# A change to a kernel

A Trainium2 kernel in raw Bass. Each change is traced through the code before it is run; then its result is given, and at the end why.

## The inputs

From the reference program:

~~~python
kernel_name = 'mk_gnn_preln_d1_gnn_r32_4bff94'
_drawn_inputs = setup_inputs
def setup_inputs(seed: int=0):
    np.random.seed(seed)
    _w = jnp.asarray
    def _rec_inputs():
        import jax
        import jax.numpy as jnp
        _gk = jax.random.key(seed)
        x = -1.686e-05 + 1 * jax.random.normal(jax.random.fold_in(_gk, 1), (3125, 160), jnp.float32)
        _s = jax.random.randint(jax.random.fold_in(_gk, 2), (25000,), 0, 3125, jnp.int32)
        _d = jax.random.randint(jax.random.fold_in(_gk, 3), (25000,), 0, 3125, jnp.int32)
        _loop = jnp.arange(3125, dtype=jnp.int32)
        src = jnp.concatenate([_s, _d, _loop])
        dst = jnp.concatenate([_d, _s, _loop])
        _o = jnp.argsort(dst, stable=True)
        src = src[_o]
        dst = dst[_o]
        edge_attr_4 = -0.000107899 + 1.00008 * jax.random.normal(jax.random.fold_in(_gk, 11), (53125, 4), jnp.float32)
        edge_attr_8 = jax.random.uniform(jax.random.fold_in(_gk, 12), (53125, 8), jnp.float32, 0.0, 1)
        return (x, src, dst, edge_attr_4, edge_attr_8)
    x, src, dst, edge_attr_4, edge_attr_8 = _rec_inputs()
    def _L0_gnn_setup():
        import jax, jax.numpy as jnp
        import numpy as np
        N = 50000
        E = 25000
        MUL0 = 64
        MUL1 = 32
        NB = 8
        HID = 64
        WNUM = MUL0 + MUL0 + MUL1 + MUL1
        D_IN = MUL0 + 3 * MUL1
        AVG_DEG = E / N
        key = jax.random.key(seed)
        ks = jax.random.split(key, 16)
        p = lambda i, s: jax.random.normal(ks[i], s, jnp.float32)
        return {'node_features': p(0, (N, D_IN)), 'edge_sh': p(1, (E, 4)), 'edge_embed': jax.random.uniform(ks[2], (E, NB), jnp.float32), 'W1_s': p(3, (MUL0, MUL0)), 'W1_v': p(4, (MUL1, MUL1)), 'fc_w1': p(5, (NB, HID)), 'fc_b1': jnp.zeros((HID,), jnp.float32), 'fc_w2': p(6, (HID, WNUM)) * 0.1, 'fc_b2': jnp.zeros((WNUM,), jnp.float32), 'W2_s': p(7, (96, 96)), 'W2_v': p(8, (96, MUL1)), 'Wsc_s': p(9, (MUL0, 96)), 'Wsc_v': p(10, (MUL1, MUL1)), 'edge_index': jax.random.randint(ks[11], (2, E), 0, N)}
    _L0_gnn_all = _L0_gnn_setup()
    _L0_gnn_in = {k: v for k, v in _L0_gnn_all.items() if k in ('W1_s', 'W1_v', 'fc_w1', 'fc_b1', 'fc_w2', 'fc_b2', 'W2_s', 'W2_v', 'Wsc_s', 'Wsc_v')}
    del _L0_gnn_all
    return {'x': x, 'src': src, 'dst': dst, 'edge_attr_4': edge_attr_4, 'edge_attr_8': edge_attr_8, 'L0_gnn_W1_s': _L0_gnn_in['W1_s'], 'L0_gnn_W1_v': _L0_gnn_in['W1_v'], 'L0_gnn_fc_w1': _L0_gnn_in['fc_w1'], 'L0_gnn_fc_b1': _L0_gnn_in['fc_b1'], 'L0_gnn_fc_w2': _L0_gnn_in['fc_w2'], 'L0_gnn_fc_b2': _L0_gnn_in['fc_b2'], 'L0_gnn_W2_s': _L0_gnn_in['W2_s'], 'L0_gnn_W2_v': _L0_gnn_in['W2_v'], 'L0_gnn_Wsc_s': _L0_gnn_in['Wsc_s'], 'L0_gnn_Wsc_v': _L0_gnn_in['Wsc_v']}
def setup_inputs(seed=0):
    import zlib
    import numpy as np
    out = dict(_drawn_inputs(seed))
    spreads = {'L0_gnn_fc_b1': (0.0, 0.1), 'L0_gnn_fc_b2': (0.0, 0.1)}
    factors = {}
    for name, (base, spread) in spreads.items():
        noise = np.random.default_rng([zlib.crc32(name.encode()), seed]).standard_normal(out[name].shape)
        drawn = base * np.exp(spread * noise) if base else spread * noise
        out[name] = jnp.asarray(drawn.astype(out[name].dtype))
    for name, factor in factors.items():
        out[name] = (out[name] * factor).astype(out[name].dtype)
    return out
~~~

## The kernel

This version passes the check below. Parts that the changes do not touch are left out, as marked.

~~~python
from contextlib import ExitStack
import concourse.bass as bass
from concourse import mybir
F32 = mybir.dt.float32
I32 = mybir.dt.int32
ALU = mybir.AluOpType
ACT = mybir.ActivationFunctionType
AX = mybir.AxisListType
N = 3125
E = 53125
D = 160
S0, V0, NC = 64, 32, 3
VD = V0 * NC
NB, HID, WN = 8, 64, 192
TE = 128
QT = 4
NQ = -(-E // (TE * QT))
NT = NQ * QT
EP = NT * TE
SLOTS = 4
NI = NQ // SLOTS
WIN = 12
AC = 4
NTN = 125
NN = N // NTN
WIDE = 112
G = 5
NG = NN // G
LEAD = 3
# ... lines 30 to 36 stand in the diff
HEAD_RAW = 3
assert NR % RG == 0
NS, ROWS = 6, 32
SLOW_FROM = NI - NS
NA, ACT_ROWS = 3, 18
ACT_FROM = NI - NA
LAST = E - (NT - 1) * TE
FETCHED = [((SLOW_FROM + m) * SLOTS + 1) * QT + QT - 1 for m in range(NS)] + [
    ((ACT_FROM + m) * SLOTS + 2) * QT + QT - 1 for m in range(NA)] + [NT - 1]
assert 0 < LAST <= ROWS and FETCHED[-1] == ((NI - 1) * SLOTS + SLOTS - 1) * QT + QT - 1
assert NI * SLOTS == NQ and NN * NTN == N and NG * G == NN and NI - LEAD == NN - 2
def build(nc, x, src_raw, src_t, src_q, dst_t, dst_q, sh_t, emb_t, w1s, w1v, fc1, fb1, fc2, fb2, w2s, w2v, wscs, wscv, out):
    ctx = ExitStack()
    with ctx:
        def sb(name, shape, dt=F32):
            return ctx.enter_context(nc.sbuf_tensor(name, shape, dt))
        def sem(name):
            return ctx.enter_context(nc.semaphore(name))
        x_flat = sb("x_sb", [NTN, NN * D])
        z_flat = sb("z_sb", [NTN, NN * D])
        hT_flat = sb("hT", [VD, NN * 2 * NTN])
# ... lines 58 to 65 stand in the diff
        emb = sb("emb", [128, SLOTS, 2 * TE])
        fb1_sb = sb("fb1_sb", [2 * HID, 1])
        fc2_sb = sb("fc2_sb", [2 * HID, 2, WN])
        fb2_sb = sb("fb2_sb", [128, WN])
        hid = sb("hid", [128, 2, 2, TE])
        src_sb = sb("src_sb", [128, NT], I32)
        raw_i = sb("raw_i", [128, NR], I32)
# ... lines 73 to 80 stand in the diff
        agg = sb("agg", [128, (N + WIN) * AC])
        ps = ctx.enter_context(nc.psum_tensor("ps", [128, 8, 512], F32))
        ident = sb("ident", [128, 128])
        w_tab = sb("w_tab", [VD, 128])
        eps = sb("eps", [128, 1])
        zero = sb("zero", [128, 1])
        slow = sb("slow", [128, NS + NA + 1, D])
        slow_i = sb("slow_i", [1, len(FETCHED) * TE], I32)
        raw_flat = sb("raw", [128, NR * D])
        raw = raw_flat.rearrange("p (r d) -> p r d", d=D)
# ... lines 91 to 94 left out
        table = nc.dram_tensor("table", [N, D], F32, kind="Internal").ap()
        agg_v = agg[:, 0:N * AC].rearrange("p (n c) -> p n c", c=AC)
        xv = x.rearrange("(t p) d -> p t d", p=NTN)
        tablev = table.rearrange("(t p) d -> p t d", p=NTN)
        def vec(ap):
            return ap.rearrange("p (m c) -> p c m", c=NC)
        tmp = ctx.enter_context(ExitStack())
        def sbt(name, shape, dt=F32):
            return tmp.enter_context(nc.sbuf_tensor(name, shape, dt))
# ... lines 104 to 117 left out
        spread = sbt("spread", [NQ, QT])
        qrow = sbt("qrow", [NQ, 1])
        early = sbt("early", [NQ, QT])
        most = sbt("most", [NQ, 1])
        widest = sbt("widest", [1, 1])
        s_x = [sem(f"s_x{g}") for g in range(NG)]
        s_raw = [sem(f"s_raw{g}") for g in range(NR // RG)]
        s_slow, s_src, s_rstat, s_rmv, s_rstd2, s_rinv = (sem("s_" + n) for n in ("slow", "src", "rstat", "rmv", "rstd2", "rinv"))
        s_idx, s_dq, s_wn, s_wo, s_oz = (sem("s_" + n) for n in ("idx", "dq", "wn", "wo", "oz"))
        s_pz, s_ident, s_iota, s_zero, s_cact, s_clear = (
            sem("s_" + n) for n in ("pz", "ident", "iota", "zero", "cact", "clear"))
        s_stat, s_std, s_rstd, s_z, s_hT, s_hTsb = (sem("s_" + n) for n in ("stat", "std", "rstd", "z", "hT", "hTsb"))
        s_tstat, s_rawi = sem("s_tstat"), sem("s_rawi")
        s_prod, s_sb, s_tabw, s_own, s_scaled, s_dve = (
            sem("s_" + n) for n in ("prod", "sb", "tabw", "own", "scaled", "dve"))
        s_mm, s_minb, s_row, s_base, s_spread, s_ones = (
            sem("s_" + n) for n in ("mm", "minb", "row", "base", "spread", "ones"))
        node_loads = [
            (w_s[0:S0, 0:S0], w1s), (w_s[0:S0, S0:], wscs),
            (w_v_in[:, 0, :], w1v.unsqueeze(1).broadcast_to([V0, NC, V0])),
            (w_v_in[:, 1, :], wscv.unsqueeze(1).broadcast_to([V0, NC, V0])),
        ]
        other_loads = [
# ... lines 141 to 147 stand in the diff
        def hT_ps(t):
            return ps[0:VD, t % 4, 0:2 * NTN].rearrange("p (a n) -> p a n", a=2)
        def prod_ps(t):
            return ps[0:NTN, 4 + (t // 2) % 3, 256 * (t % 2):256 * (t % 2) + S0 + 128]
        minb_ps, most_ps = ps[:, 7, 0:NT], ps[0:1, 3, 0:NQ]
        def pair_ps(k):
            return ps[0:NTN, 4 + k % 3, :].rearrange("p (t d) -> p t d", d=256)[:, :, 0:D]
        def node_sp(sp):
            sp.dma_start(raw_i[:, :], src_raw).then_inc(s_rawi, 16)
            for g in range(NG):
                for lo, hi in ((0, WIDE), (WIDE, NTN)):
                    sp.dma_start(x_sb[lo:hi, g * G:g * G + G, :], xv[lo:hi, g * G:g * G + G, :]).then_inc(s_x[g], 16)
# ... lines 160 to 162 left out
            for m, t in enumerate(FETCHED):
                sp.dma_start(slow_i[:, m * TE:m * TE + TE], src_q[t:t + 1, :]).then_inc(s_slow, 16)
            sp.dma_start(sh_sb[:, :, :], sh_t).then_inc(s_idx, 16)
            sp.wait_ge(s_oz, 1)
            for dst, w in other_loads:
                sp.dma_start(dst, w).then_inc(s_wo, 16)
            for t0, t1, pairs in stores:
                sp.wait_ge(s_sb, pairs)
                for lo, hi in ((0, WIDE), (WIDE, NTN)):
                    sp.dma_start(tablev[lo:hi, t0:t1, :], prod[lo:hi, t0:t1, :]).then_inc(s_tabw, 16)
            sp.wait_ge(s_spread, 1)
        def node_pool(pool):
            nc.gpsimd.memset(ident[:, :], 0.0).then_inc(s_ident, 1)
            pool.wait_ge(s_ident, 1)
            nc.gpsimd.affine_select(out=ident[:, :], in_=ident[:, :], compare_op=ALU.not_equal, fill=1.0, base=0,
                                    pattern=[[-1, 128]], channel_multiplier=1).then_inc(s_ident, 1)
            nc.gpsimd.iota(qrow[:, :], pattern=[[0, 1]], base=0, channel_multiplier=NTN,
# ... lines 180 to 186 stand in the diff
                           allow_small_or_imprecise_dtypes=True).then_inc(s_iota, 1)
            pool.wait_ge(s_rawi, 16)
            for r in range(NR):
                nc.gpsimd.indirect_dma_start(
                    raw[:, r, :], None, x,
                    bass.IndirectOffsetOnAxis(ap=raw_i[:, r:r + 1], axis=0)).then_inc(s_raw[r // RG], 16)
            pool.wait_ge(s_src, 16)
            pool.wait_ge(s_spread, 1)
        def node_act(act):
# ... lines 196 to 199 left out
            nc.scalar.copy(emb[:, :, :], zero[:, 0:1].unsqueeze(2).broadcast_to([128, SLOTS, 2 * TE]))
            act.wait_ge(s_own, 2)
            act.wait_ge(s_wn, 16 * len(node_loads))
            nc.scalar.activation(w_s[0:S0, :], w_s[0:S0, :], ACT.Copy, scale=S0 ** -0.5)
            for comp in range(NC):
                ins = nc.scalar.activation(w_tab[:, V0 * comp:V0 * (comp + 1)], w_v_in[:, 0, :], ACT.Copy,
                                           scale=own_c[:, comp:comp + 1])
            ins.then_inc(s_scaled, 1)
# ... lines 208 to 214 left out
            def clear(lo, hi):
                nc.scalar.copy(agg[:, lo:hi], zero[:, 0:1].broadcast_to([128, hi - lo])).then_inc(s_cact, 1)
# ... lines 217 to 238 left out
        def node_dve(dve):
            chain = [0]
            def link(ins):
                chain[0] += 1
                ins.then_inc(s_dve, 1)
# ... lines 244 to 248 left out
            def mean_and_variance(g):
                dve.wait_ge(s_tstat, g * G + G)
                for t in range(g * G, g * G + G):
                    ins = nc.vector.bn_aggr(meanvar[:, t, :], stats[:, t, :])
                ins.then_inc(s_stat, 1)
            def scale_and_bias(g):
# ... lines 255 to 257 left out
                nc.vector.scalar_tensor_tensor(nmr[:, sl], meanvar[:, sl, 0], -1.0, rstd[:, sl],
                                               ALU.mult, ALU.mult).then_inc(s_rstd, 1)
                dve.wait_ge(s_rstd, g + 1)
            def normalised(g):
                for t in range(g * G, g * G + G):
                    nc.vector.tensor_scalar(z_sb[:, t, :], x_sb[:, t, :], rstd[:, t:t + 1], nmr[:, t:t + 1],
                                            ALU.mult, ALU.add).then_inc(s_z, 1)
            def minima():
                dve.wait_ge(s_dq, 16)
                dve.wait_ge(s_iota, 1)
                nc.vector.tensor_reduce(dmax[:, :], dq[:, :, :], AX.X, ALU.max)
                link(nc.vector.tensor_reduce(dmin[:, :], dq[:, :, :], AX.X, ALU.min))
                link(nc.vector.scalar_tensor_tensor(early[:, :], dmin[:, :], -float(SLOTS),
                                                    qrow[:, :].broadcast_to([NQ, QT]), ALU.mult, ALU.add))
                nc.vector.tensor_tensor(spread[:, :], dmax[:, :], dmin[:, :], ALU.subtract)
                link(nc.vector.tensor_scalar(early[:, :], early[:, :], float(NTN * (SLOTS * (LEAD - 1) - 2)), float(WIN),
                                             ALU.is_gt, ALU.mult))
                link(nc.vector.tensor_tensor(spread[:, :], spread[:, :], early[:, :], ALU.add))
                nc.vector.tensor_tensor(diag[:, :, :], dmin[:, :].unsqueeze(1).broadcast_to([NQ, NQ, QT]),
                                        ident[0:NQ, 0:NQ].unsqueeze(2).broadcast_to([NQ, NQ, QT]), ALU.mult)
                nc.vector.tensor_reduce(most[:, :], spread[:, :], AX.X, ALU.max).then_inc(s_mm, 1)
            def output_weights():
                dve.wait_ge(s_wo, 16 * len(other_loads))
# ... lines 281 to 287 stand in the diff
                for r in range(g * RG, g * RG + RG):
                    nc.vector.bn_stats(raw_stats[:, r, :], raw[:, r, :]).then_inc(s_rstat, 1)
                dve.wait_ge(s_rstat, g * RG + RG)
                for r in range(g * RG, g * RG + RG):
                    ins = nc.vector.bn_aggr(raw_mv[:, r, :], raw_stats[:, r, :])
                ins.then_inc(s_rmv, 1)
            def raw_scale(g):
                sl = slice(g * RG, g * RG + RG)
                dve.wait_ge(s_rstd2, g + 1)
                nc.vector.reciprocal(raw_rstd[:, sl], raw_rstd[:, sl])
                nc.vector.tensor_copy(raw_mean[:, sl], raw_mv[:, sl, 0]).then_inc(s_rinv, 1)
            def windows():
                dve.wait_ge(s_idx, 32)
                dve.wait_ge(s_minb, 1)
                nc.vector.scalar_tensor_tensor(dstrel[:, 0:NT], dst_sb[:, :], float(WIN), minb_ps,
                                               ALU.add, ALU.subtract)
                nc.vector.tensor_scalar_add(base[:, :], minb_ps[0:1, :], -float(WIN)).then_inc(s_base, 1)
            def passes_needed():
                dve.wait_ge(s_row, 1)
                link(nc.vector.tensor_reduce(widest[:, :], most_ps, AX.X, ALU.max))
# ... lines 308 to 313 left out
            nc.vector.memset(ps[64:96, 0, 2 * TE:3 * TE], 0.0).then_inc(s_pz, 1)
# ... lines 315 to 317 left out
            nc.vector.memset(w_tab[:, V0 * NC:], 0.0).then_inc(s_own, 1)
# ... lines 319 to 344 left out
        def node_pe(pe):
# ... lines 346 to 371 left out
            nc.tensor.transpose(most_ps, most[:, :], ident[0:NQ, 0:NQ]).then_inc(s_row, 1)
# ... lines 373 to 377 left out
        gath = sb("gath", [128, SLOTS, QT, D])
        P = sb("P", [128, 2, QT, PC])
        hr = sb("hr", [128, D])
        hrT = sb("hrT", [VD, 2, TE])
        aggT = sb("aggT", [128, AC, NTN])
        hTt = sb("hTt", [VD, 2, NTN])
        gates = [sb(f"gates{k}", [NTN, V0]) for k in range(3)]
        xh = [sb(f"xh{k}", [NTN, D]) for k in range(3)]
        res = [sb(f"res{k}", [NTN, D]) for k in range(3)]
        p_emb = [sem(f"p_emb{h}") for h in range(SLOTS // 2)]
        p_gath = [sem(f"p_gath{u}") for u in range(SLOTS)]
        p_last = [sem(f"p_last{j}") for j in range(QT)]
        p_slow = [sem(f"p_slow{m}") for m in range(len(FETCHED))]
        p_hidps, p_hid, p_w, p_prod, p_S, p_out, p_agg, p_win = (
# ... lines 392 to 401 stand in the diff
        rawT_ps = ps[0:VD, 0, 2 * TE:4 * TE].rearrange("p (a n) -> p a n", a=2)
        raw_ps = ps[:, 0, 2 * TE:2 * TE + D]
        def landed(i, u):
            whole = (i + 1) * (16 * QT)
            if u == 1 and isinstance(i, int) and i >= SLOW_FROM:
                return whole - 16 * (i - SLOW_FROM + 1)
            if u == 2 and isinstance(i, int) and i >= ACT_FROM:
                return whole - 16 * (i - ACT_FROM + 1)
            if u < SLOTS - 1 or isinstance(i, int) and i < RAW_FROM:
# ... lines 411 to 414 left out
        def out_ps(u):
            return ps[:, 6 + u % 2, 0:QT * WIN * AC].rearrange("p (j n c) -> p j n c", j=QT, c=AC)
        def last_ps(j):
            lo = WIN * AC * (j % 2) * (j < 2)
            return ps[:, (2, 2, 3, 7)[j], lo:lo + WIN * AC].rearrange("p (n c) -> p n c", c=AC)
        o_ps = [ps[0:NTN, 7, 2 * TE:2 * TE + WN], ps[0:NTN, 1, 0:WN], ps[0:NTN, 0, 0:WN]]
        def of(t):
            return 0 if not isinstance(t, int) or t < NN - 2 else t - (NN - 3)
# ... lines 423 to 429 left out
        def passes():
            with nc.Block() as block:
                @block.sync
                def _(sp):
                    def embeddings(i, u):
                        q = i * SLOTS + u
                        if i > 0:
                            sp.wait_ge(p_hidps, q - SLOTS + 2)
                        sp.dma_start(emb[0:2 * NB, u:u + 2, :], emb_t[:, q * 2 * TE:(q + 2) * 2 * TE].rearrange(
                            "p (u e) -> p u e", u=2)).then_inc(p_emb[u // 2], 16)
                    def store(t):
                        sp.wait_ge(n_res, t + 1)
                        sp.dma_start(out[bass.ds(t * NTN, NTN), :], res[of(t)][:, :]).then_inc(n_out, 16)
                    def fetch(m, p, r):
                        sp.dma_start(slow[p:p + 1, m, :], table[bass.ds(r, 1), :]).then_inc(p_slow[m], 16)
# ... lines 445 to 474 left out
                def _(pool):
                    pool.wait_ge(s_tabw, TABLE_IN)
                    for q in range(NQ):
                        u = q % SLOTS
                        if q >= SLOTS:
                            pool.wait_ge(p_prod, q - SLOTS + 1)
                            pool.wait_ge(p_w, q - 1)
                        raw_tile = u == SLOTS - 1 and q // SLOTS >= RAW_FROM
                        slow_tile = u == 1 and q // SLOTS >= SLOW_FROM or u == 2 and q // SLOTS >= ACT_FROM
                        for j in range(QT - raw_tile - slow_tile):
                            t = q * QT + j
                            arrived = p_gath[u] if q < NQ - 1 else p_last[j]
                            nc.gpsimd.indirect_dma_start(
                                gath[:, u, j, :], None, table,
                                bass.IndirectOffsetOnAxis(ap=src_sb[:, t:t + 1], axis=0)).then_inc(arrived, 16)
                    for u in range(SLOTS):
                        pool.wait_ge(p_gath[u], landed(NI - 1 - u // (SLOTS - 1), u))
                    for j in range(QT - 1):
                        pool.wait_ge(p_last[j], 16)
                @block.scalar
                def _(act):
                    def node_columns(t, added):
                        act.wait_ge(p_agg, added)
# ... lines 498 to 501 left out
                        nc.scalar.copy(hTt.rearrange("p a n -> p (a n)"),
                                       hT_flat[:, bass.ds(t * (2 * NTN), 2 * NTN)]).then_inc(n_cols, 1)
                    def node_tile(t):
# ... lines 505 to 509 left out
                        nc.scalar.activation(res[k][:, 0:S0], o_ps[k][:, 0:S0], ACT.Silu).then_inc(n_act, 1)
                    def step(i, u, tile=None):
                        q = i * SLOTS + u
                        act.wait_ge(p_hidps, q + 1)
                        if not (isinstance(i, int) and q < 2):
                            act.wait_ge(p_w, q - 1)
                        ins = nc.scalar.activation(hid[:, u % 2, :, :].rearrange("p g e -> p (g e)"), hid_ps(u), ACT.Silu,
                                                   bias=fb1_sb[:, 0:1])
                        if i >= SLOW_FROM and u == 0:
                            act.wait_ge(p_slow[i - SLOW_FROM], 16 * TE)
                            act.wait_ge(p_prod, q - 2)
                            ins = nc.scalar.copy(gath[:, 1, QT - 1, :], slow[:, i - SLOW_FROM, :])
                        if i >= ACT_FROM and u == 1:
                            act.wait_ge(p_slow[NS + i - ACT_FROM], 16 * TE)
                            act.wait_ge(p_prod, q - 2)
                            ins = nc.scalar.copy(gath[:, 2, QT - 1, :], slow[:, NS + i - ACT_FROM, :])
                        if i >= RAW_TO and u == 2:
                            act.wait_ge(p_slow[NS + NA], 16 * LAST)
                            act.wait_ge(p_prod, q - 2)
                            ins = nc.scalar.copy(gath[:, SLOTS - 1, QT - 1, :], slow[:, NS + NA, :])
                        with_raw = RAW_FROM <= i < RAW_TO
                        if with_raw and u == 0:
                            ins = nc.scalar.copy(hrT[:, :, :], rawT_ps)
                        if with_raw and u == 2:
                            act.wait_ge(p_prod, q - 2)
                            ins = nc.scalar.copy(gath[:, SLOTS - 1, QT - 1, :], raw_ps)
                        ins.then_inc(p_hid, 1)
                        if isinstance(i, int) and i == 0 and u < 2:
                            act.wait_ge(p_prime, 2 * u + 2)
                        else:
                            act.wait_ge(p_prod, q - 1)
                        nc.scalar.copy(w_ps(u)[:, :, 0:WN],
                                       fb2_sb[:, :].unsqueeze(1).broadcast_to([128, QT, WN])).then_inc(p_seed, 1)
# ... lines 543 to 548 left out
                    rows = []
                    def fetch_rows(i, u):
# ... lines 551 to 561 left out
                        for n in range(n0 + ACT_ROWS * u // SLOTS, min(n0 + ACT_ROWS * (u + 1) // SLOTS, n1)):
                            m, p = NS + n // TE, n % TE
                            act.dma_start(slow[p:p + 1, m, :], table[bass.ds(rows[n - n0], 1), :]).then_inc(p_slow[m], 16)
                    def raw_std(g):
                        act.wait_ge(p_rmv, g - HEAD_RAW + 1)
                        sl = slice(g * RG, g * RG + RG)
                        nc.scalar.activation(raw_rstd[:, sl], raw_mv[:, sl, 1], ACT.Sqrt,
                                             bias=eps[:, 0:1]).then_inc(p_rstd, 1)
# ... lines 570 to 578 left out
                    node_columns(NN - 2, (NQ - 2) * QT)
                    node_tile(NN - 2)
                    node_tile(NN - 1)
                    act.wait_ge(n_res, NN)
                    act.dma_start(out[N - NTN + WIDE:N, :], res[2][WIDE:NTN, :]).then_inc(n_out, 16)
                @block.vector
                def _(dve):
                    nc.vector.tensor_scalar_add(dstrel[:, 0:NT], dstrel[:, 0:NT], -float(WIN))
                    nc.vector.tensor_scalar(base[:, :], base[:, :], float(WIN), float(N - 1),
                                            ALU.add, ALU.min).then_inc(p_win, 1)
# ... lines 589 to 636 stand in the diff
                            max_val=(N - 1) * AC, skip_runtime_bounds_check_because="base is clamped to [0, N)")[1]
                    def add_windows(q, u, cols, more=True, tile=None):
# ... lines 639 to 645 stand in the diff
                                dve.wait_ge(n_act, tile + 1)
                            if not (isinstance(q, int) and q == 0 and j == 0):
                                dve.wait_ge(p_agg, q * QT + j)
                            a = agg[:, bass.ds(cols[j], WIN * AC)]
                            nc.vector.tensor_tensor(a, out_ps(u)[:, j, :, :].rearrange("p n c -> p (n c)"), a,
                                                    ALU.add).then_inc(p_agg, 1)
                    def last_add(j, col):
                        dve.wait_ge(p_out, NQ + max(j, 1))
                        dve.wait_ge(p_agg, NT - QT + j)
                        a = agg[:, bass.ds(col, WIN * AC)]
                        nc.vector.tensor_tensor(a, last_ps(j).rearrange("p n c -> p (n c)"), a, ALU.add).then_inc(p_agg, 1)
                    def with_input(t):
                        if not (isinstance(t, int) and (t == 0 or of(t))):
                            dve.wait_ge(n_res, t)
                        nc.vector.scalar_tensor_tensor(xh[of(t)][:, :], z_flat[:, bass.ds(t * D, D)], 0.0,
                                                       x_flat[:, bass.ds(t * D, D)], ALU.max, ALU.add).then_inc(
                                                           n_xlast if of(t) else n_xh, 1)
                    def gated(t):
                        dve.wait_ge(n_act, t + 1)
                        g = gates[of(t)][:, :].unsqueeze(1).broadcast_to([NTN, NC, V0])
                        v = o_ps[of(t)][:, 96:192].rearrange("p (c m) -> p c m", c=NC)
                        nc.vector.tensor_tensor(vec(res[of(t)][:, S0:D]), v, g, ALU.mult).then_inc(n_gate, 1)
                    def residual(t):
# ... lines 669 to 674 left out
                        nc.vector.tensor_tensor(r, r, xh[of(t)][:, :], ALU.add).then_inc(n_res, 1)
                    def raw_moments(g):
                        dve.wait_ge(s_raw[g], 16 * RG)
                        for r in range(g * RG, g * RG + RG):
                            nc.vector.bn_stats(raw_stats[:, r, :], raw[:, r, :]).then_inc(p_rstat, 1)
                        dve.wait_ge(p_rstat, (g - HEAD_RAW + 1) * RG)
                        for r in range(g * RG, g * RG + RG):
                            ins = nc.vector.bn_aggr(raw_mv[:, r, :], raw_stats[:, r, :])
                        ins.then_inc(p_rmv, 1)
                    def raw_scale(g):
                        sl = slice(g * RG, g * RG + RG)
                        dve.wait_ge(p_rstd, g - HEAD_RAW + 1)
                        nc.vector.reciprocal(raw_rstd[:, sl], raw_rstd[:, sl])
                        nc.vector.tensor_copy(raw_mean[:, sl], raw_mv[:, sl, 0]).then_inc(p_rinv, 1)
                        dve.wait_ge(p_rinv, g - HEAD_RAW + 1)
                    def raw_rows(i):
                        r = i - RAW_FROM
                        nc.vector.tensor_tensor(hr[:, :], raw_flat[:, bass.ds(r * D, D)],
                                                raw_mean[:, bass.ds(r, 1)].broadcast_to([128, D]),
                                                ALU.subtract).then_inc(p_rsub, 1)
                        dve.wait_ge(p_rsub, r + 1)
                        nc.vector.scalar_tensor_tensor(hr[:, :], hr[:, :], 0.0,
                                                       raw_rstd[:, bass.ds(r, 1)].broadcast_to([128, D]),
                                                       ALU.max, ALU.mult).then_inc(p_rh, 1)
# ... lines 699 to 705 stand in the diff
                            if tile is not None and u == 0:
                                dve.wait_ge(n_cols, tile + 1)
                            if isinstance(i, int) and q == NQ - 1:
                                return last(tile, u, cols)
                            add_windows(q - 2, u, cols, tile=tile if u == 1 else None)
                        products(i, q, u)
                        if tile is not None:
                            if u == 1:
                                gated(tile)
                                with_input(tile)
                        if u == 0 and not (isinstance(i, int) and (i < RAW_FROM - 1 or i + 1 >= RAW_TO)):
                            if not (isinstance(i, int) and i < RAW_FROM):
                                dve.wait_ge(p_hidps, q + 1)
                            raw_rows(i + 1)
                        if tile is not None:
                            if u == 3:
                                residual(tile)
                            if u == 3 and isinstance(i, int) and i == NI - 2:
                                with_input(NN - 2)
                                with_input(NN - 1)
                    def last(tile, u, third):
                        cols, rest = columns(NQ - 2), columns(NQ - 1)
# ... lines 728 to 754 left out
                    dve.wait_ge(p_agg, NT)
                @block.tensor
                def _(pe):
                    def prime(bank):
                        nc.tensor.matmul(ps[:, bank, 0:256 + WN], x_flat[:, 0:128], x_flat[:, 0:256 + WN],
                                         start=True, stop=True).then_inc(p_prime, 1)
                    def hidden(i, q, u):
                        with_raw = not (isinstance(i, int) and (i < RAW_FROM or i >= RAW_TO))
                        if with_raw and u == 0:
                            pe.wait_ge(p_rh, i - RAW_FROM + 1)
                        pe.wait_ge(p_emb[u // 2], (i + 1) * 16)
                        if not (isinstance(q, int) and q < 2):
                            pe.wait_ge(p_hid, q - 1)
                        ins = nc.tensor.matmul(hid_ps(u), fc1_sb[:, :], emb[:, u, :], start=True, stop=True)
                        if with_raw and u == 0:
                            nc.tensor.transpose(rawT_ps[0:S0, 0, :], hr[:, 0:S0], ident[:, :])
                            ins = nc.tensor.transpose(rawT_ps[:, 1, :], hr[:, S0:D], ident[:, :])
                        if with_raw and u == 2:
                            nc.tensor.matmul(raw_ps[:, 0:S0], hrT[0:S0, 0, :], w_s[0:S0, 0:S0], start=True, stop=True)
                            ins = nc.tensor.matmul(raw_ps[:, S0:D], hrT[:, 1, :], w_tab[:, 0:VD], start=True, stop=True)
                        ins.then_inc(p_hidps, 1)
                    def weights(q, u):
                        pe.wait_ge(p_hid, q + 1)
                        pe.wait_ge(p_seed, q + 1)
                        for g in range(2):
                            ins = nc.tensor.matmul(w_ps(u)[:, 2 * g:2 * g + 2, 0:WN], hid[:, u % 2, g, :], fc2_sb[:, :, :],
# ... lines 781 to 793 stand in the diff
                        if not (isinstance(q, int) and q < 2):
                            pe.wait_ge(p_agg, (q - 1) * QT)
                        for j in range(QT):
                            ins = scatter_tile(P[:, u % 2, j, :], S[:, u % 2, j, :, :], out_ps(u)[:, j, :, :])
                        ins.then_inc(p_out, 1)
                    def last_scatter(j):
                        u = SLOTS - 1
                        pe.wait_ge(p_prod, NQ + j)
                        if j == 0:
                            pe.wait_ge(p_S, NQ)
                        if j == 3:
                            pe.wait_ge(p_agg, NT - 2 * QT)
                        scatter_tile(P[:, u % 2, j, :], S[:, u % 2, j, :, :], last_ps(j)).then_inc(p_out, 1)
                    def own_part(o, h0, h1):
                        nc.tensor.matmul(o[:, 0:96], h0, w_s[:, S0:], start=True, stop=False, skip_group_check=True)
# ... lines 809 to 818 stand in the diff
                        if not (isinstance(t, int) and t == 0):
                            pe.wait_ge(n_gate, t)
                        own_part(o_ps[of(t)], hTt[:, 0, :], hTt[:, 1, :])
                        sums_part(o_ps[of(t)], [aggT[:, k, :] for k in range(AC)])
                    def step(i, u, tile=None):
                        q = i * SLOTS + u
                        first = isinstance(i, int) and i == 0
                        if u < SLOTS - 1:
                            hidden(i, q + 1, u + 1)
                        elif not (isinstance(i, int) and i == NI - 1):
# ... lines 829 to 831 left out
                        if not (first and u < 2):
                            if tile is not None and u == 3:
                                pe.wait_ge(n_gate, tile + 1)
                            scatter(q - 2, u)
                        if tile is not None and u == 1:
# ... lines 837 to 858 left out
                    pe.wait_ge(p_agg, NT)
                    sums_part(o_ps[2], [agg_v[:, N - NTN:N, k] for k in range(AC)])
            nums = [s.num for s in pass_sems]
# ... lines 862 to 865 left out
        with nc.Fori(0, end, WIN):
            passes()
def kernel(**inputs):
# ... lines 869 to 874 left out
    dst = np.pad(a["dst"], (0, pad), mode="edge")
    sh = np.pad(a["edge_attr_4"], ((0, pad + QT * TE), (0, 0)))
    emb = np.pad(a["edge_attr_8"], ((0, pad), (0, 0))).reshape(NQ, 2, 2, TE, NB).transpose(2, 4, 0, 1, 3)
    emb = emb.reshape(2 * NB, NQ * 2 * TE)
    p = "L0_gnn_"
    arrays = {
        "x": a["x"],
        "src_raw": src.reshape(NT, TE).T[:, (RAW_FROM + 1) * SLOTS * QT - 1:RAW_TO * SLOTS * QT:SLOTS * QT],
        "src_t": src.reshape(NT, TE).T,
        "src_q": src.reshape(NT, TE),
        "dst_t": dst.reshape(NT, TE).T,
        "dst_q": dst.reshape(NQ, QT, TE),
        "sh_t": sh.reshape(NT + QT, TE, 4).transpose(1, 0, 2),
        "emb_t": emb,
        "w1s": a[p + "W1_s"], "w1v": a[p + "W1_v"],
        "fc1": a[p + "fc_w1"], "fb1": a[p + "fc_b1"][:, None],
        "fc2": a[p + "fc_w2"], "fb2": a[p + "fc_b2"][None, :],
        "w2s": a[p + "W2_s"], "w2v": a[p + "W2_v"],
        "wscs": a[p + "Wsc_s"], "wscv": a[p + "Wsc_v"],
    }
    arrays = {k: np.ascontiguousarray(v) for k, v in arrays.items()}
    nc = bacc.Bacc("TRN2", target_bir_lowering=False, num_devices=1)
    aps = [nc.dram_tensor(k, v.shape, mybir.dt.from_np(v.dtype), kind="ExternalInput").ap() for k, v in arrays.items()]
    o = nc.dram_tensor("out", (N, D), F32, kind="ExternalOutput").ap()
# ... lines 899 to 901 left out
~~~

## The check

Each version is built for the chip and then run in the instruction-level simulator with its race detector on. The run must end, and the outputs must be finite and agree with the reference within bounds. A version can fail by a data race, a semaphore race, a deadlock, NaN or inf, wrong values, a read of memory that it has not written, or a refusal by the build. The simulator fills memory that was never written with NaN and refuses most reads of bytes that still belong to an earlier tile.

## Change 1, to the kernel above

~~~diff
--- before.py
+++ after.py
@@ -30,7 +30,8 @@
 EPS = 1e-5
 DVE_CLEAR = 5120
 WARM_NODES = 17
-PC = 320
+PC = 256
+SPANS = [(0, 160), (0, 128), (128, 192), (160, 192)]
 RAW_FROM, RAW_TO = 1, NI - 1
 NR = RAW_TO - RAW_FROM
 RG = 6
@@ -58,8 +59,7 @@
         x_sb = x_flat.rearrange("p (t d) -> p t d", d=D)
         z_sb = z_flat.rearrange("p (t d) -> p t d", d=D)
         hT = hT_flat.rearrange("p (t a n) -> p t a n", a=2, n=NTN)
-        wo_v = sb("wo_v", [VD, V0])
-        wo_s = sb("wo_s", [128, 96])
+        wo = sb("wo", [128, sum(hi - lo for lo, hi in SPANS)])
         w_s = sb("w_s", [VD, S0 + 96])
         w_own = sb("w_own", [VD, NC, V0])
         fc1_sb = sb("fc1_sb", [128, 2 * HID])
@@ -73,8 +73,8 @@
         dstrel = sb("dstrel", [128, NT + QT])
         sh_sb = sb("sh_sb", [128, NT + QT, 4])
         iota = sb("iota", [128, WIN])
-        M = sb("M", [128, QT, WIN])
-        S = sb("S", [128, 2, QT, WIN, 4])
+        S = sb("S", [128, 2, QT, WIN, 5])
+        turned = sb("turned", [128, QT, VD])
         base = sb("base", [1, NT])
         base_i = sb("base_i", [1, NT], I32)
         widest_i = sb("widest_i", [1, 1], I32)
@@ -141,7 +141,9 @@
             (fc1_sb[0:NB, 0:HID], fc1), (fc1_sb[NB:2 * NB, HID:], fc1),
             (fb1_sb[0:HID, :], fb1), (fb1_sb[HID:, :], fb1), (fc2_sb[0:HID, 0, :], fc2), (fc2_sb[HID:, 1, :], fc2),
             (fb2_sb[:, :], fb2.broadcast_to([128, WN])),
-            (wo_v[:, :], w2v), (wo_s[0:S0, :], w2s[0:S0, :]), (wo_s[96:128, :], w2s[S0:96, :]),
+            (wo[0:S0, 0:96], w2s[0:S0, :]), (wo[S0:96, 96:128], w2v[S0:96, :]), (wo[96:128, 128:160], w2v[S0:96, :]),
+            (wo[V0:2 * V0, 160:256], w2s[S0:96, :]), (wo[S0:128, 256:288], w2v[0:S0, :]),
+            (wo[S0:128, 288:320], w2v[0:S0, :]), (wo[0:V0, 320:352], w2v[S0:96, :]), (wo[S0:128, 352:384], w2v[0:S0, :]),
         ]
         stores = [(0, 6, 3), (6, 12, 6), (12, 18, 9), (18, 22, 11), (22, NN, 13)]
         TABLE_IN = 32 * len(stores)
@@ -180,7 +182,7 @@
                            allow_small_or_imprecise_dtypes=True).then_inc(s_iota, 1)
             nc.gpsimd.memset(fc1_sb[:, :], 0.0)
             nc.gpsimd.memset(fc2_sb[:, :, :], 0.0)
-            nc.gpsimd.memset(wo_s[:, :], 0.0).then_inc(s_oz, 1)
+            nc.gpsimd.memset(wo[:, :], 0.0).then_inc(s_oz, 1)
             nc.gpsimd.memset(dstrel[:, NT:], 0.0)
             nc.gpsimd.memset(slow[:, NS + NA, :], 0.0)
             nc.gpsimd.iota(iota[:, :], pattern=[[1, WIN]], base=0, channel_multiplier=0,
@@ -281,7 +283,7 @@
                 dve.wait_ge(s_wn, 16 * len(node_loads))
                 nc.vector.tensor_tensor(w_own[:, :, :], w_v_in[:, 1, :].unsqueeze(1).broadcast_to([VD, NC, V0]),
                                         own_c[:, :].unsqueeze(2).broadcast_to([VD, NC, V0]), ALU.mult)
-                for ap, k in ((wo_v[:, :], c), (wo_s[0:96, :], c), (wo_s[96:128, :], c * 3.0 ** -0.5)):
+                for ap, k in ((wo[:, 0:160], c), (wo[:, 160:256], c * 3.0 ** -0.5), (wo[:, 256:], c)):
                     nc.vector.tensor_scalar_mul(ap, ap, k)
             def raw_moments(g):
                 dve.wait_ge(s_raw[g], 16 * RG)
@@ -392,10 +394,10 @@
             sem("p_" + n) for n in ("hidps", "hid", "w", "prod", "S", "out", "agg", "win"))
         p_rstat, p_rmv, p_rstd, p_rinv, p_rsub, p_rh = (
             sem("p_" + n) for n in ("rstat", "rmv", "rstd", "rinv", "rsub", "rh"))
-        p_prime, p_seed, p_M = (sem("p_" + n) for n in ("prime", "seed", "M"))
+        p_prime, p_seed, p_M, p_turn, p_dot = (sem("p_" + n) for n in ("prime", "seed", "M", "turn", "dot"))
         n_cols, n_ps, n_act, n_xh, n_xlast, n_gate, n_res, n_out = (
             sem("n_" + n) for n in ("cols", "ps", "act", "xh", "xlast", "gate", "res", "out"))
-        pass_sems = p_emb + p_gath + p_last + p_slow + [p_rstat, p_rmv, p_rstd, p_rinv, p_rsub, p_rh, p_prime, p_seed, p_M, p_hidps, p_hid, p_w, p_prod, p_S, p_out, p_agg, p_win,
+        pass_sems = p_emb + p_gath + p_last + p_slow + [p_rstat, p_rmv, p_rstd, p_rinv, p_rsub, p_rh, p_prime, p_seed, p_M, p_turn, p_dot, p_hidps, p_hid, p_w, p_prod, p_S, p_out, p_agg, p_win,
                                       n_cols, n_ps, n_act, n_xh, n_xlast, n_gate, n_res, n_out]
         def hid_ps(u):
             return ps[:, u % 2, 0:2 * TE]
@@ -589,48 +591,67 @@
                     dve.wait_ge(p_win, 1)
                     nc.vector.tensor_scalar_mul(base_i[:, :], base[:, :], float(AC)).then_inc(p_win, 1)
                     dve.wait_ge(p_win, 2)
-                    def matches(q):
+                    def matches(q, u):
                         t = q * QT
-                        if not (isinstance(q, int) and q == 0):
-                            dve.wait_ge(p_S, q)
-                        nc.vector.tensor_tensor(M[:, :, :], iota[:, :].unsqueeze(1).broadcast_to([128, QT, WIN]),
+                        if not (isinstance(q, int) and q < 2):
+                            dve.wait_ge(p_out, q - 1)
+                        nc.vector.tensor_tensor(S[:, u % 2, :, :, 0], iota[:, :].unsqueeze(1).broadcast_to([128, QT, WIN]),
                                                 dstrel[:, bass.ds(t, QT)].unsqueeze(2).broadcast_to([128, QT, WIN]),
                                                 ALU.is_equal).then_inc(p_M, 1)
                     def selectors(q, u):
                         dve.wait_ge(p_M, q + 1)
                         nc.vector.tensor_tensor(
-                            S[:, u % 2, :, :, :], M[:, :, :].unsqueeze(3).broadcast_to([128, QT, WIN, 4]),
+                            S[:, u % 2, :, :, 1:5],
+                            S[:, u % 2, :, :, 0].unsqueeze(3).broadcast_to([128, QT, WIN, 4]),
                             sh_sb[:, bass.ds(q * QT, QT), :].unsqueeze(2).broadcast_to([128, QT, WIN, 4]),
                             ALU.mult).then_inc(p_S, 1)
                     def products(i, q, u):
                         dve.wait_ge(p_gath[u], landed(i, u))
                         dve.wait_ge(p_w, q + 1)
                         w, g, pu = w_ps(u), gath[:, u, :, :], P[:, u % 2, :, :]
-                        nc.vector.tensor_tensor(pu[:, :, 0:128].rearrange("p j (a m) -> p j a m", a=2),
+                        nc.vector.tensor_tensor(turned.rearrange("p j (c m) -> p j c m", c=NC),
+                                                g[:, :, S0:D].rearrange("p j (c m) -> p j c m", c=NC),
+                                                sh_sb[:, bass.ds(q * QT, QT), 1:4].unsqueeze(3).broadcast_to(
+                                                    [128, QT, NC, V0]), ALU.mult).then_inc(p_turn, 1)
+                        nc.vector.tensor_tensor(pu.rearrange("p j (a m) -> p j a m", m=S0)[:, :, 0:4:3, :],
                                                 w[:, :, 0:128].rearrange("p j (a m) -> p j a m", a=2),
                                                 g[:, :, 0:S0].unsqueeze(2).broadcast_to([128, QT, 2, S0]), ALU.mult)
-                        for a in range(2):
-                            lo = 128 + V0 * a
-                            ins = nc.vector.tensor_tensor(
-                                pu[:, :, 128:PC].rearrange("p j (c a m) -> p j c a m", c=NC, a=2)[:, :, :, a, :],
-                                w[:, :, lo:lo + V0].unsqueeze(2).broadcast_to([128, QT, NC, V0]),
-                                g[:, :, S0:D].rearrange("p j (c m) -> p j c m", c=NC), ALU.mult)
-                        ins.then_inc(p_prod, 1)
+                        dve.wait_ge(p_turn, q + 1)
+                        nc.vector.tensor_reduce(pu[:, :, 160:192], turned.rearrange("p j (c m) -> p j m c", c=NC),
+                                                AX.X, ALU.add).then_inc(p_dot, 1)
+                        nc.vector.tensor_tensor(
+                            pu[:, :, 64:160].rearrange("p j (c m) -> p j c m", c=NC),
+                            w[:, :, 128:160].unsqueeze(2).broadcast_to([128, QT, NC, V0]),
+                            g[:, :, S0:D].rearrange("p j (c m) -> p j c m", c=NC), ALU.mult)
+                        dve.wait_ge(p_dot, q + 1)
+                        nc.vector.tensor_tensor(pu[:, :, 160:192], w[:, :, 160:192], pu[:, :, 160:192],
+                                                ALU.mult).then_inc(p_prod, 1)
                     def last_products(j):
+                        k = j
                         u = SLOTS - 1
                         if j < QT - 1:
                             dve.wait_ge(p_last[j], 16)
                         dve.wait_ge(p_w, NQ)
                         w, g, pj = w_ps(u)[:, j, :], gath[:, u, j, :], P[:, u % 2, j, :]
+                        t = (NQ - 1) * QT + j
+                        nc.vector.tensor_tensor(turned[:, j, :].rearrange("p (c m) -> p c m", c=NC),
+                                                g[:, S0:D].rearrange("p (c m) -> p c m", c=NC),
+                                                sh_sb[:, t, 1:4].unsqueeze(2).broadcast_to([128, NC, V0]),
+                                                ALU.mult).then_inc(p_turn, 1)
                         nc.vector.tensor_tensor(
-                            pj[:, 0:128].rearrange("p (a m) -> p a m", a=2),
+                            pj.rearrange("p (a m) -> p a m", m=S0)[:, 0:4:3, :],
                             w[:, 0:128].rearrange("p (a m) -> p a m", a=2),
                             g[:, 0:S0].unsqueeze(1).broadcast_to([128, 2, S0]), ALU.mult)
+                        dve.wait_ge(p_turn, NQ + k)
+                        nc.vector.tensor_reduce(pj[:, 160:192], turned[:, j, :].rearrange("p (c m) -> p m c", c=NC),
+                                                AX.X, ALU.add).then_inc(p_dot, 1)
                         nc.vector.tensor_tensor(
-                            pj[:, 128:PC].rearrange("p (c a m) -> p c a m", c=NC, a=2),
-                            w[:, 128:WN].rearrange("p (a m) -> p a m", a=2).unsqueeze(1).broadcast_to([128, NC, 2, V0]),
-                            g[:, S0:D].rearrange("p (c m) -> p c m", c=NC).unsqueeze(2).broadcast_to([128, NC, 2, V0]),
-                            ALU.mult).then_inc(p_prod, 1)
+                            pj[:, 64:160].rearrange("p (c m) -> p c m", c=NC),
+                            w[:, 128:160].unsqueeze(1).broadcast_to([128, NC, V0]),
+                            g[:, S0:D].rearrange("p (c m) -> p c m", c=NC), ALU.mult)
+                        dve.wait_ge(p_dot, NQ + k)
+                        nc.vector.tensor_tensor(pj[:, 160:192], w[:, 160:192], pj[:, 160:192],
+                                                ALU.mult).then_inc(p_prod, 1)
                     def columns(q):
                         return nc.values_load_multi_w_load_instructions(
                             base_i[0:1, bass.ds(q * QT, QT)], engines=[mybir.EngineType.DVE], min_val=0,
@@ -639,7 +660,7 @@
                         dve.wait_ge(p_out, q + 1)
                         for j in range(QT):
                             if more and j == 0:
-                                matches(q + 2)
+                                matches(q + 2, u)
                             if more and j == 1:
                                 selectors(q + 2, u)
                             if tile is not None and j == 0:
@@ -699,7 +720,7 @@
                     def step(i, u, tile=None):
                         q = i * SLOTS + u
                         if isinstance(i, int) and q < 2:
-                            matches(q)
+                            matches(q, u)
                             selectors(q, u)
                         else:
                             cols = columns(q - 2)
@@ -781,13 +802,9 @@
                                                    start=False, stop=True, skip_group_check=True)
                         ins.then_inc(p_w, 1)
                     def scatter_tile(pj, sj, oj):
-                        nc.tensor.matmul(oj[0:64, :, 0:3], pj[:, 64:128], sj[:, :, 1:4], start=True, stop=True)
-                        nc.tensor.matmul(oj[0:64, :, 3], pj[:, 0:64], sj[:, :, 0], start=True, stop=True)
-                        for c in range(NC):
-                            lo = 128 + 64 * c
-                            ins = nc.tensor.matmul(oj[64:128, :, c:4:3 - c], pj[:, lo:lo + 64], sj[:, :, 0:2 + c:1 + c],
-                                                   start=(c == 0), stop=(c == NC - 1), skip_group_check=True)
-                        return ins
+                        nc.tensor.matmul(oj[:, :, 0], pj[:, 0:128], sj[:, :, 1], start=True, stop=True)
+                        nc.tensor.matmul(oj[0:64, :, 1:4], pj[:, 128:192], sj[:, :, 0:3], start=True, stop=True)
+                        return nc.tensor.matmul(oj[64:128, :, 1:4], pj[:, 192:256], sj[:, :, 2:5], start=True, stop=True)
                     def scatter(q, u):
                         pe.wait_ge(p_prod, q + 1)
                         pe.wait_ge(p_S, q + 1)
@@ -809,10 +826,11 @@
                         nc.tensor.matmul(o[:, 96:192], h1, w_own.rearrange("p c k -> p (c k)"),
                                          start=False, stop=False, skip_group_check=True)
                     def sums_part(o, sums):
-                        nc.tensor.matmul(o[:, 0:96], sums[3], wo_s[:, :], start=False, stop=False, skip_group_check=True)
-                        for k in range(NC):
-                            ins = nc.tensor.matmul(o[:, 96 + V0 * k:96 + V0 * (k + 1)], sums[k][0:VD, :], wo_v[:, :],
-                                                   start=False, stop=(k == NC - 1), skip_group_check=True)
+                        at = 0
+                        for k, (lo, hi) in enumerate(SPANS):
+                            ins = nc.tensor.matmul(o[:, lo:hi], sums[k], wo[:, at:at + hi - lo],
+                                                   start=False, stop=(k == AC - 1), skip_group_check=True)
+                            at += hi - lo
                         ins.then_inc(n_ps, 1)
                     def node_tile(t):
                         pe.wait_ge(n_cols, t + 1)
~~~

### Trace

1. Hunks in order.
- `PC` goes from 320 to 256. `SPANS` has widths 160, 128, 64, 32, sum 384.
- `wo_v` and `wo_s` become `wo` [128, 384].
- `M` is removed. `S` gets an innermost dim of 5, and `turned` [128, 4, 96] is added.
- `other_loads` has eight `wo` loads in place of three. The Pool memset and the DVE scaling now address `wo`.
- `p_turn` and `p_dot` are added.
- `matches` writes plane 0 of `S` and waits on `p_out`. `selectors` writes planes 1 to 4.
- `products` and `last_products` use a new column layout and reduce a dot product.
- `scatter_tile` has three matmuls. `sums_part` has four full-height matmuls.

2. Constants: NQ = 104, NT = 416, NI = 26, NN = 25, NR = 24. The new P columns are 0:64 scalar × w[0:64], 64:160 vector × w[128:160] (components 0, 1, 2), 160:192 w[160:192] × dot, and 192:256 scalar × w[64:128]. With m=64, the slice `0:4:3` picks blocks 0 and 3, so the scalar products land at 0:64 and 192:256.

3. Does the scatter fill every output element? `oj[:, :, 0]` takes P 0:128 times sh0. `oj[0:64, :, 1:4]` takes P 128:192 times (match, sh0, sh1). `oj[64:128, :, 1:4]` takes P 192:256 times sh1..sh3. Columns 0..3 on all 128 partitions are written once, each with `start=True` and no accumulation. A later `first_mm` in the bank clears bits and not data, as the Trainium skill's PSUM page states, so the earlier results remain.

4. Do the sums match `wo`?
- Column 0: rows 0:64 hold scalar·sh0, rows 64:96 component 0·sh0, rows 96:128 component 1·sh0. `wo[0:64, 0:96]`, `wo[64:96, 96:128]` and `wo[96:128, 128:160]` send them to outputs 0:96, 96:128 and 128:160.
- Column 1: rows 32:64 hold dot·match, rows 64:128 scalar·sh1. `wo[32:64, 160:256]` goes to outputs 0:96, and `wo[64:128, 256:288]` to 96:128.
- Column 2: rows 0:32 hold component 2·sh0, rows 64:128 scalar·sh2. `wo[64:128, 288:320]` goes to 128:160, and `wo[0:32, 320:352]` to 160:192.
- Column 3: rows 64:128 hold scalar·sh3, and `wo[64:128, 352:384]` goes to 160:192.

Unwanted rows meet zeros from the memset. The 3^-0.5 factor covers exactly 160:256, the dot weights. All terms of the old result are present.

5. Padded edges: plane 0 is not multiplied by sh. Can padding add something? The dot is a sum over sh 1..3, and sh is padded with zeros, so the dot is 0. Component 2·match has zero weight. Both contributions vanish, given finite rows; `slow[:, NS + NA, :]` is memset.

6. Loads: each shape agrees, for example `wo[V0:2 * V0, 160:256]` and `w2s[S0:96, :]` are both 32×96. SP waits `s_oz` 1, incremented by the `wo` memset, before any load. DVE waits `16 * len(other_loads)`, which follows the longer list. Every byte that is scaled has been written.

7. `matches` and PE. Trip q = 0: no wait, at the start of the block. Trip q = 2: it is called by `add_windows(0, ...)` after `p_out` ≥ 1, and its own wait is `p_out` ≥ 1, so scatter(0) has finished with S[0]. Middle q = 50: it waits 49, so scatter(48) is done. Last q = 103: it needs 102, so scatter(101) is done. The `u` passed is that of the current step, so the parity of `S` agrees with `selectors`. The removed wait on `p_S` protected `M`; here scatter(q-2) itself waited `p_S` ≥ q-1, so `p_out` implies that the old selector finished reading.

8. `selectors` waits `p_M` ≥ q+1 before reading plane 0. PE's `p_S` ≥ q+1 therefore covers plane 0 too. Planes 0 and 1:5 are disjoint elements, so the instruction does not overwrite its own input.

9. `turned` is one buffer. In products(q), `p_turn` reaches q+1 before the reduce reads it, and `p_dot` ≥ q+1 is waited before the final multiply. The next trip's write follows that wait. q = 0: values 1 and 1. q = 50: 51 and 51. The last ordinary trip, q = 102, ends at 103. `last_products(j)` raises each to 104+j, and waits `NQ + k` with k = j. PE's waits `NQ + j` on `p_prod` fit calls in ascending j; the calls themselves are left out.

10. Is the in-place P 160:192 ordered? Reduce writes, `p_dot` is waited, then the multiply reads and writes identical elements. The VectorE page warns that DRAIN does not make a same-engine read-after-write safe; these two waits are exactly what it asks for.

11. `p_prod` now sits on a multiply that does not read `gath`. Can `gath` be refilled early? The two product instructions that read it without a semaphore are older in the same strict-FIFO Vector queue. Moreover the last multiply waits for `p_dot`, but the 64:160 product issues after that reduce, so it relies on queue order. This is a write-after-read order across in-order completion, not the stale-read case, and PE's reads of P 0:160 rest on the same in-order completion. The multiply's own reads of w 160:192 precede its increment, so ACT's reseed after `p_prod` is safe.

12. P reuse: `add_windows(q - 2, ...)` waits `p_out` ≥ q-1 before products(q) writes P[u%2]. The corresponding order inside `last` is left out.

13. The early read of `gath` in `turned` comes after both `landed(i, u)` and `p_w` ≥ q+1. The rows ACT copies in are covered through `p_hid`, then PE, then `p_w`. For j = 3 in the tail, `p_w` ≥ 104 covers the copy made at q = 102.

14. Operand legality: all Vector operands have at most three free dims; the reduce input is [4, 32, 3] with steps 96, 1, 32. At most one input is in PSUM. Matmul operands are fp32 SBUF, outputs start at partitions 0 or 64, and columns are at most 160, each within one bank.

15. `sums_part` reads 128 rows of every column. `add_windows` adds on all 128 partitions, so agg's rows exist. The copy into `aggT` is left out; the old `sums[3]` already used 128 rows. `own_part` starts o 0:96, then writes 96:192 on clear bits; its bits are set in all 192 columns, so spans 0:160 and 0:128 accumulate. `n_ps` still rises once.

16. Space: the persistent part grows by 896 - 192 + 384 + 1536 = 2624 bytes and P shrinks by 2048. The printed buffers of the pass come to about 192 KB against about 213 KB. Both semaphores are in `pass_sems`, created beside `p_M`, in the same order. Left-out lines might name `M`, `wo_v` or one-argument `matches`; nothing printed shows it.

17. Weighing: no printed line leads to a failure. The riskiest new access is the write of plane 0 of `S` while PE may read it, closed by `dve.wait_ge(p_out, q - 1)`. Next comes `turned`, closed by the `p_turn` and `p_dot` waits. The forecast is a pass, the remaining doubt lying in the hidden tail of `last`.

Verdict before the run: it passes the check (chance of passing: 87 in 100).

### Result

The version passed the check.

## Why change 1 passed

A near version failed with a data race:

~~~text
PsumBankConflict: PSUM bank conflict (core 0): PE WRITE(ps) and the earlier PE WRITE(ps) both use PSUM bank 7, partitions 0-31, and nothing orders them: the earlier instruction is PE instruction #324 and engine PE is only synchronized with PE instructions through #291. PSUM collision: two Tensor Engine matmuls from different row tiles (stationary operands at SBUF partitions 32 and 0, tiling mode 32x128) write the same PSUM bank quadrant (partitions 0-124 and 0-124) without ordering. The PE array runs different row tiles of one tiling mode concurrently; on trn2 this is NRT error 1004 (PSUM_COLLISION) at 4 or more fp32 columns per matmul and silently wrong sums at 1-2 columns.
[cut]
~~~

From that version to this one (the hunks that bear on the fault; 7 others are left out):

~~~diff
--- before.py
+++ after.py
@@ -32,5 +32,5 @@
 WARM_NODES = 17
 PC = 256
-MATCH = 4
+SPANS = [(0, 160), (0, 128), (128, 192), (160, 192)]
 RAW_FROM, RAW_TO = 1, NI - 1
 NR = RAW_TO - RAW_FROM
@@ -60,8 +60,5 @@
         z_sb = z_flat.rearrange("p (t d) -> p t d", d=D)
         hT = hT_flat.rearrange("p (t a n) -> p t a n", a=2, n=NTN)
-        wo_0 = sb("wo_0", [128, 96 + 2 * V0])
-        wo_sv = sb("wo_sv", [128, V0])
-        wo_vs2 = sb("wo_vs2", [V0, V0])
-        wo_vv = sb("wo_vv", [2 * V0, 96])
+        wo = sb("wo", [128, sum(hi - lo for lo, hi in SPANS)])
         w_s = sb("w_s", [VD, S0 + 96])
         w_own = sb("w_own", [VD, NC, V0])
@@ -145,7 +142,7 @@
             (fb1_sb[0:HID, :], fb1), (fb1_sb[HID:, :], fb1), (fc2_sb[0:HID, 0, :], fc2), (fc2_sb[HID:, 1, :], fc2),
             (fb2_sb[:, :], fb2.broadcast_to([128, WN])),
-            (wo_0[0:S0, 0:96], w2s[0:S0, :]), (wo_0[S0:96, 96:96 + V0], w2v[S0:96, :]),
-            (wo_0[96:128, 96 + V0:], w2v[S0:96, :]), (wo_sv[S0:128, :], w2v[0:S0, :]),
-            (wo_vs2[:, :], w2v[S0:96, :]), (wo_vv[V0:2 * V0, :], w2s[S0:96, :]),
+            (wo[0:S0, 0:96], w2s[0:S0, :]), (wo[S0:96, 96:128], w2v[S0:96, :]), (wo[96:128, 128:160], w2v[S0:96, :]),
+            (wo[V0:2 * V0, 160:256], w2s[S0:96, :]), (wo[S0:128, 256:288], w2v[0:S0, :]),
+            (wo[S0:128, 288:320], w2v[0:S0, :]), (wo[0:V0, 320:352], w2v[S0:96, :]), (wo[S0:128, 352:384], w2v[0:S0, :]),
         ]
         stores = [(0, 6, 3), (6, 12, 6), (12, 18, 9), (18, 22, 11), (22, NN, 13)]
@@ -186,5 +183,5 @@
             nc.gpsimd.memset(fc1_sb[:, :], 0.0)
             nc.gpsimd.memset(fc2_sb[:, :, :], 0.0)
-            nc.gpsimd.memset(wo_0[:, :], 0.0).then_inc(s_oz, 1)
+            nc.gpsimd.memset(wo[:, :], 0.0).then_inc(s_oz, 1)
             nc.gpsimd.memset(dstrel[:, NT:], 0.0)
             nc.gpsimd.memset(slow[:, NS + NA, :], 0.0)
@@ -287,5 +284,5 @@
                 nc.vector.tensor_tensor(w_own[:, :, :], w_v_in[:, 1, :].unsqueeze(1).broadcast_to([VD, NC, V0]),
                                         own_c[:, :].unsqueeze(2).broadcast_to([VD, NC, V0]), ALU.mult)
-                for ap, k in ((wo_0[:, :], c), (wo_sv[S0:128, :], c), (wo_vs2[:, :], c), (wo_vv[V0:2 * V0, :], c * 3.0 ** -0.5)):
+                for ap, k in ((wo[:, 0:160], c), (wo[:, 160:256], c * 3.0 ** -0.5), (wo[:, 256:], c)):
                     nc.vector.tensor_scalar_mul(ap, ap, k)
             def raw_moments(g):
@@ -830,10 +827,9 @@
                                          start=False, stop=False, skip_group_check=True)
                     def sums_part(o, sums):
-                        for rows, k, lo, weight in (
-                                (slice(0, 128), 0, 0, wo_0), (slice(V0, 2 * V0), 3, 0, wo_vv), (slice(S0, 128), 1, 96, wo_sv),
-                                (slice(S0, 128), 2, 96 + V0, wo_sv), (slice(S0, 128), 3, 96 + 2 * V0, wo_sv),
-                                (slice(0, V0), 2, 96 + 2 * V0, wo_vs2)):
-                            ins = nc.tensor.matmul(o[:, lo:lo + weight.shape[1]], sums[k][rows, :], weight[rows, :],
-                                                   start=False, stop=(weight is wo_vs2), skip_group_check=True)
+                        at = 0
+                        for k, (lo, hi) in enumerate(SPANS):
+                            ins = nc.tensor.matmul(o[:, lo:hi], sums[k], wo[:, at:at + hi - lo],
+                                                   start=False, stop=(k == AC - 1), skip_group_check=True)
+                            at += hi - lo
                         ins.then_inc(n_ps, 1)
                     def node_tile(t):
~~~

The change could most easily have broken in `sums_part`, where several matmuls accumulate into one `o` in one PSUM bank. The new code uses the full height every time: `nc.tensor.matmul(o[:, lo:hi], sums[k], wo[:, at:at + hi - lo], ...)`. Each contracts partitions 0 to 127, so no two are different row tiles. Rows that must not contribute meet zeros from `nc.gpsimd.memset(wo[:, :], 0.0)`, which SP awaits before the loads.

The near version sliced rows instead: `slice(V0, 2 * V0)` with `wo_vv` and `slice(0, V0)` with `wo_vs2`. Those are 32-row operands starting at partitions 32 and 0, written to the same `o`. The message reports exactly those starts, mode 32x128, bank 7 and partitions 0-124, which fits `o_ps[0]`. The two matmuls are likely these two, since the message prints no source line. Program order on PE did not order them for the detector.

The rule is in the message and in the PSUM page: different row tiles of one tiling mode must not write one bank quadrant unsynchronised. The page measured error 1004 at 4 or more fp32 columns. The near pair is 96 and 32 columns wide. The near version on a chip: not run.

The trace in hindsight. The forecast was right. Step 15 came closest, noting that `sums_part` "reads 128 rows of every column", but it checked only that those rows exist and that the bits are set. It never asked about row tiles in one bank, the risk the near run shows. Step 4 did close the zero rows that full height needs.

Step 16 is false: "grows by 896 - 192 + 384 + 1536 = 2624 bytes". `wo` is 1536 bytes against 128 + 384 for `wo_v` and `wo_s`, so the first term is 1024 and the total 2752.

Step 11 is true but incomplete in "PE's reads of P 0:160": the scalar product also writes columns 192:256, so PE's reads of those rest on the same queue order.

The result settles the doubt over the hidden tail of `last` and the left-out lines (steps 12 and 16) for the simulator only.

To carry over. When matmuls that accumulate into one PSUM bank are regrouped by contraction rows, check the start partition and height of each stationary operand. Zero-padded full-height weights avoid different row tiles of one tiling mode, which PE program order does not keep apart.
